# A change to a kernel

A Trainium2 kernel in raw Bass. Each change is traced through the code before it is run; then its result is given, and at the end why.

## The inputs

The reference program's inputs, by name, type and shape:

~~~text
x: float32 [128, 32, 128]
ctx_1024: float32 [128, 257, 128]
mask_1x1xSxS2_ik0: int32 [1, 1, 32, 257]
L0_xattn_Wq: float32 [128, 128]
L0_xattn_Wkv: float32 [256, 128]
L0_xattn_Wout: float32 [128, 128]
L0_xattn_bout: float32 [128]
L0_attn_ln1_w: float32 [6, 128]
L0_attn_ln1_b: float32 [6, 128]
L0_attn_wq: float32 [6, 128, 128]
L0_attn_wk: float32 [6, 128, 128]
L0_attn_wv: float32 [6, 128, 128]
L0_attn_wo: float32 [6, 128, 128]
L0_attn_bo: float32 [6, 128]
L0_attn_ln2_w: float32 [6, 128]
L0_attn_ln2_b: float32 [6, 128]
L0_attn_w1: float32 [6, 128, 512]
L0_attn_w2: float32 [6, 512, 128]
L0_ffn_ln_gamma: float32 [128]
L0_ffn_ln_beta: float32 [128]
L0_ffn_router_w: float32 [8, 128]
L0_ffn_gate_up_w: float32 [8, 768, 128]
L0_ffn_down_w: float32 [8, 128, 384]
L0_ffn_shared_gate_up_w: float32 [256, 128]
L0_ffn_shared_down_w: float32 [128, 128]
L1_xattn_q_w: float32 [128, 128]
L1_xattn_q_b: float32 [128]
L1_xattn_k_w: float32 [128, 128]
L1_xattn_k_b: float32 [128]
L1_xattn_v_w: float32 [128, 128]
L1_xattn_v_b: float32 [128]
L1_xattn_o_w: float32 [128, 128]
L1_xattn_o_b: float32 [128]
L1_attn_w_qkv: float32 [384, 128]
L1_attn_b_qkv: float32 [384]
L1_attn_w_out: float32 [128, 128]
L1_attn_b_out: float32 [128]
L1_ffn_w_g: float32 [128, 8]
L1_ffn_c_fc: float32 [8, 128, 512]
L1_ffn_c_proj: float32 [8, 512, 128]
L2_xattn_Wq: float32 [16, 128, 8]
L2_xattn_Wk: float32 [16, 128, 8]
L2_xattn_Wv: float32 [16, 128, 8]
L2_xattn_Wo: float32 [128, 128]
L2_attn_W_Q: float32 [8, 16, 16]
L2_attn_W_K: float32 [8, 16, 16]
L2_attn_W_V: float32 [8, 16, 16]
L2_attn_W_G: float32 [128, 128]
L2_attn_W_O: float32 [128, 128]
L2_attn_gn_weight: float32 [128]
L2_attn_gn_bias: float32 [128]
L2_ffn_w1: float32 [512, 128]
L2_ffn_b1: float32 [512]
L2_ffn_w2: float32 [128, 512]
L2_ffn_b2: float32 [128]
L3_xattn_wq: float32 [128, 128]
L3_xattn_bq: float32 [128]
L3_xattn_wk: float32 [128, 128]
L3_xattn_bk: float32 [128]
L3_xattn_wv: float32 [128, 128]
L3_xattn_bv: float32 [128]
L3_xattn_wo: float32 [128, 128]
L3_xattn_bo: float32 [128]
L3_attn_ln1_g: float32 [128]
L3_attn_ln1_b: float32 [128]
L3_attn_ln2_g: float32 [128]
L3_attn_ln2_b: float32 [128]
L3_attn_ca_sub_w: float32 [2, 384, 128]
L3_attn_ca_Wl_w: float32 [1, 2]
L3_attn_ca_W_w: float32 [384, 128]
L3_attn_ca_B_w: float32 [384, 128]
L3_attn_ca_sub_b: float32 [2, 384]
L3_attn_ca_Wl_b: float32 [1, 2]
L3_attn_ca_W_b: float32 [384]
L3_attn_ca_B_b: float32 [384]
L3_attn_cp_sub_w: float32 [2, 128, 128]
L3_attn_cp_Wl_w: float32 [1, 2]
L3_attn_cp_W_w: float32 [128, 128]
L3_attn_cp_B_w: float32 [128, 128]
L3_attn_cp_sub_b: float32 [2, 128]
L3_attn_cp_Wl_b: float32 [1, 2]
L3_attn_cp_W_b: float32 [128]
L3_attn_cp_B_b: float32 [128]
L3_attn_cf_sub_w: float32 [2, 512, 128]
L3_attn_cf_Wl_w: float32 [1, 2]
L3_attn_cf_W_w: float32 [512, 128]
L3_attn_cf_B_w: float32 [512, 128]
L3_attn_cf_sub_b: float32 [2, 512]
L3_attn_cf_Wl_b: float32 [1, 2]
L3_attn_cf_W_b: float32 [512]
L3_attn_cf_B_b: float32 [512]
L3_attn_cm_sub_w: float32 [2, 128, 512]
L3_attn_cm_Wl_w: float32 [1, 2]
L3_attn_cm_W_w: float32 [128, 512]
L3_attn_cm_B_w: float32 [128, 512]
L3_attn_cm_sub_b: float32 [2, 128]
L3_attn_cm_Wl_b: float32 [1, 2]
L3_attn_cm_W_b: float32 [128]
L3_attn_cm_B_b: float32 [128]
L3_ffn_ln1_w: float32 [128]
L3_ffn_ln2_w: float32 [128]
L3_ffn_Wq: float32 [128, 128]
L3_ffn_bq: float32 [128]
L3_ffn_Wk: float32 [128, 32]
L3_ffn_bk: float32 [32]
L3_ffn_Wv: float32 [128, 32]
L3_ffn_bv: float32 [32]
L3_ffn_qn_w: float32 [8]
L3_ffn_kn_w: float32 [8]
L3_ffn_Wg: float32 [8, 8]
L3_ffn_bg: float32 [8]
L3_ffn_Wo: float32 [128, 128]
L3_ffn_bo: float32 [128]
L3_ffn_Wr: float32 [128, 8]
L3_ffn_br: float32 [8]
L3_ffn_W1: float32 [8, 128, 512]
L3_ffn_b1: float32 [8, 512]
L3_ffn_W2: float32 [8, 256, 128]
L3_ffn_b2: float32 [8, 128]
~~~

## The kernel

This version passes the check below. Parts that the changes do not touch are left out, as marked.

~~~python
from contextlib import ExitStack
import numpy as np
import concourse.bass as bass
from concourse import mybir
ALU = mybir.AluOpType
ACT = mybir.ActivationFunctionType
AX = mybir.AxisListType
F32 = mybir.dt.float32
BF16 = mybir.dt.bfloat16
P = 128
S = 32
B = 128
TOK = B * S
TILES = TOK // P
BPT = P // S
TPC = 4
CHUNK = TPC * P
CHUNKS = TILES // TPC
# ... lines 19 to 26 left out
    row = np.arange(P)
# ... lines 28 to 37 left out
    scale = (np.arange(0, d, 2, dtype=np.float32) + np.float32(0.4 * d)) / np.float32(1.4 * d)
    sc = scale[None] ** (pos / np.float32(512.0))[:, None]
    inv = (1.0 / np.float32(10000.0) ** (np.arange(d // 2, dtype=np.float32) / np.float32(d // 2)))
# ... lines 41 to 47 left out
    inv = (1.0 / np.float32(10000.0) ** (np.arange(0, 8, 2, dtype=np.float32) / np.float32(8)))
# ... lines 49 to 72 left out
CONSTANTS = constants()
# ... lines 74 to 81 left out
        self.nc, self.packs, self.X, self.const_sb = nc, packs, x_sb, const_sb
    def const2(self, first, second):
        (at, width), (at2, width2) = CONST_AT[first], CONST_AT[second]
        assert at2 == at + width
        return self.const_sb[:, at:at2 + width2]
    def const(self, name):
        at, width = CONST_AT[name]
        return self.const_sb[:, at:at + width]
class Link:
    def __init__(self, eng, sem, done):
        self.eng, self.sem, self.done, self.count = eng, sem, done, 0
# ... lines 93 to 96 left out
class Scope(ExitStack):
    def __init__(self, core, name):
        super().__init__()
        self.core, self.nc, self.name, self.sems = core, core.nc, name, []
    def sb(self, name, shape, dt=F32):
        return self.enter_context(self.nc.sbuf_tensor(f"{self.name}_{name}", shape, dt))
    def banks(self):
        return self.enter_context(self.nc.psum_tensor(f"{self.name}_psum", [P, 8, 512], F32))
    def sem(self, name):
        sem = self.enter_context(self.nc.semaphore(f"{self.name}_{name}"))
        self.sems.append(sem)
        return sem
# ... lines 109 to 113 left out
        s_w = self.sem("weights")
        dram, at = self.core.packs[source]
        tile = self.sb("weights", list(dram.shape))
        def fetch(eng):
            eng.dma_start(tile[:], dram).then_inc(s_w, 16)
        return (lambda name: tile[:, at[name][0]:at[name][0] + at[name][1]]), lambda eng: eng.wait_ge(s_w, 16), fetch
    def open_block(self):
        self.block_guard = self.nc.Block()
        return self.block_guard.__enter__()
    def close_block(self):
        self.block_guard.__exit__(None, None, None)
        self.clear()
# ... lines 126 to 128 left out
            def _(pool):
                for sem in self.sems:
                    pool.sem_clear(sem)
# ... lines 132 to 134 left out
def spread(ap, reps, axis):
    shape = list(ap.shape)
    shape.insert(axis, reps)
    return ap.unsqueeze(axis).to_broadcast(shape)
class Norm:
    def __init__(self, sc, name, eps, rms=False):
        self.eps, self.rms = sc.core.const(eps), rms
        self.mhalf = sc.core.const("mhalf")
        self.stats = sc.sb(name + "_stats", [P, 2, TPC, 6])
        self.moments = sc.sb(name + "_moments", [P, 2, TPC, 2])
        self.square = sc.sb(name + "_square", [P, 2, TPC]) if rms else None
        self.rstd = sc.sb(name + "_rstd", [P, 2, 2, TPC])
        self.s_stats = sc.sem(name + "_stats")
        self.s_moments = sc.sem(name + "_moments")
        self.s_square = sc.sem(name + "_square")
        self.s_var = sc.sem(name + "_var")
        self.s_rstd = sc.sem(name + "_rstd")
# ... lines 152 to 168 left out
        var = self.square[:, u] if self.rms else self.moments[:, u, :, 1]
# ... lines 170 to 181 left out
def small_attention(core, name, weights, heads, scale, context=None, mask=None, second=None,
                    keep=None, rotate=None, qk_norm=False, post=None, softmax=True):
    nc, X = core.nc, core.X
    dh = P // heads
    G = heads // 4
    GW = 4 * dh
    GB = G * BPT
    own, head_of, ident = core.const(f"own{dh}"), core.const(f"heads{heads}"), core.const("ident")
    dest = keep if keep is not None else X
    PAIRS = CHUNKS // 2
    with Scope(core, name) as sc:
        psum = sc.banks()
        w, arrived, fetch = sc.weights(weights)
        norm = Norm(sc, "ln", "eps5")
        norm2 = Norm(sc, "ln2", second[0], rms=second[1]) if second else None
        Y = sc.sb("normed", [P, 2, TPC, P])
        Y2 = sc.sb("normed2", [P, 2, TPC, P]) if second else Y
        hT = sc.sb("hT", [P, 2, CHUNK])
        cT = sc.sb("cT", [P, 2, CHUNK]) if context is not None else hT
        qT = sc.sb("qT", [P, 2, CHUNK])
        kT = sc.sb("kT", [P, 2, CHUNK])
        q_heads = sc.sb("q_heads", [P, 4, BPT, heads, S])
        v_own = core.hT_all[:].rearrange("p (t b c) -> p t b c", b=BPT, c=P)
        by_key = sc.sb("by_key", [P, 2, G * P])
        E = sc.sb("E", [P, 4, GB, S])
        ET = sc.sb("ET", [P, 4, G, P])
        top = sc.sb("top", [P, 4, GB])
        total = sc.sb("total", [P, 8, 2, GB])
        O = sc.sb("O", [P, 4, GB, GW])
        O_own = sc.sb("O_own", [P, 4, BPT, P])
        aT = sc.sb("aT", [P, 2, 4, CHUNK])
        rot = sc.sb("rot", [P, 2, 4, CHUNK]) if rotate else None
        scratch = sc.sb("scratch", [P, 2, 2, CHUNK]) if qk_norm or post else None
        s_zero, s_ctx = sc.sem("zero"), [sc.sem("ctx0"), sc.sem("ctx1")]
        s_norm, s_norm2, s_turn, s_hT = sc.sem("norm"), sc.sem("norm2"), sc.sem("turn"), sc.sem("hT")
        s_proj, s_q, s_k, s_v = sc.sem("proj"), sc.sem("q"), sc.sem("k"), sc.sem("v")
        s_heads, s_score, s_mask = sc.sem("heads"), sc.sem("score"), sc.sem("mask")
        s_by_key, s_by_key_out = sc.sem("by_key"), sc.sem("by_key_out")
        s_top, s_sub, s_exp, s_sum = sc.sem("top"), sc.sem("sub"), sc.sem("exp"), sc.sem("sum")
        s_recip, s_eT, s_ET, s_pv = sc.sem("recip"), sc.sem("eT"), sc.sem("ET"), sc.sem("pv")
        s_scaled, s_own, s_fold, s_aT = sc.sem("scaled"), sc.sem("own"), sc.sem("fold"), sc.sem("aT")
        s_out, s_done, s_post = sc.sem("out"), sc.sem("done"), sc.sem("post")
# ... lines 224 to 235 left out
            s_var, s_var_sb = sc.sem("var"), sc.sem("var_sb")
# ... lines 237 to 247 left out
        block = sc.open_block()
        @block.sync
        def _(sp):
            fetch(sp)
            if context is not None:
                for u in range(2):
                    sp.dma_start(cT[:, u], context[:, u * CHUNK:(u + 1) * CHUNK]).then_inc(s_ctx[u], 16)
                with sp.Fori(1, PAIRS) as i:
                    for u in range(2):
                        sp.wait_ge(s_proj, i * 2 - 1 + u)
                        sp.dma_start(cT[:, u], context[:, bass.ds((i * 2 + u) * CHUNK, CHUNK)]).then_inc(s_ctx[u], 16)
# ... lines 259 to 326 left out
                def scores(n):
                    pe.wait_ge(s_by_key_out, i * 8 + n + 1)
                    if n >= 1:
                        pe.wait_ge(s_mask if mask else s_sub, i * 8 + n)
                    for g in range(G):
                        last = pe.transpose(psum[:, 1, g * P:(g + 1) * P], by_key[:, n % 2, g * P:(g + 1) * P], ident)
                    last.then_inc(s_score, 1)
                def turn(n):
                    pe.wait_ge(s_exp if softmax else s_mask, i * 8 + n + 1)
                    if n >= 2:
                        pe.wait_ge(s_ET, i * 8 + n - 1)
                    for g in range(G):
                        last = pe.transpose(psum[:, 2 + n % 2, g * P:(g + 1) * P],
                                            E[:, n % 4, g * BPT:(g + 1) * BPT].rearrange("p b k -> p (b k)"), ident)
                    last.then_inc(s_eT, 1)
# ... lines 342 to 436 left out
        def _(dve):
# ... lines 438 to 442 left out
                    dve.tensor_scalar(br[:, a * S:(a + 1) * S], core.const(rotate[2 * a]), w(("bq", "bk")[a]), None,
                                      ALU.mult).then_inc(s_kept, 1)
# ... lines 445 to 450 left out
            with dve.Fori(0, PAIRS) as i:
# ... lines 452 to 494 left out
                def head(n):
# ... lines 496 to 505 left out
                        dve.tensor_tensor(e, src, spread(core.const("causal_neg"), GB, 1), ALU.add).then_inc(s_mask, 1)
# ... lines 507 to 509 left out
                        dve.tensor_tensor(e, src, spread(core.const("causal"), GB, 1), ALU.mult).then_inc(s_kept, 1)
# ... lines 511 to 516 left out
                    dve.tensor_tensor(e, src, spread(top[:, n % 4], S, 2), ALU.subtract).then_inc(s_sub, 1)
                def sums(n):
                    dve.wait_ge(s_exp, i * 8 + n + 1)
                    dve.tensor_reduce(total[:, n, 0], E[:, n % 4], AX.X, ALU.add).then_inc(s_sum, 1)
                    dve.wait_ge(s_sum, i * 8 + n + 1)
                    dve.reciprocal(total[:, n, 1], total[:, n, 0]).then_inc(s_recip, 1)
                def scaled(n):
                    src = psum[:, 4 + n % 2].rearrange("p (m c) -> p m c", c=GW)
                    mine = O_own[:, n % 4].rearrange("p b (g c) -> p g b c", c=GW)
                    by_group = lambda a: a.rearrange("p (g b) c -> p g b c", b=BPT)
                    own_all = spread(spread(own, G, 1), BPT, 2)
                    dve.wait_ge(s_pv, i * 8 + n + 1)
                    if not softmax:
                        dve.tensor_tensor(mine, by_group(src), own_all, ALU.mult).then_inc(s_scaled, 1)
                        return
                    dve.wait_ge(s_recip, i * 8 + n + 1)
                    dve.tensor_tensor(O[:, n % 4], src, spread(total[:, n, 1], GW, 2), ALU.mult).then_inc(s_scaled, 1)
                    dve.wait_ge(s_scaled, i * 8 + n + 1)
                    dve.tensor_tensor(mine, by_group(O[:, n % 4]), own_all, ALU.mult).then_inc(s_own, 1)
# ... lines 536 to 542 left out
                if post == "group_norm":
                    for u in range(2):
                        dve.wait_ge(s_aT, i * 2 + u + 1)
# ... lines 546 to 548 left out
                        dve.wait_ge(s_centred, i * 2 + u + 1)
                        dve.tensor_tensor(scratch[:, u, 0], aT[:, u, 1], aT[:, u, 1], ALU.mult).then_inc(s_dev, 1)
                    for u in range(2):
                        dve.wait_ge(s_sig, i * 2 + u + 1)
                        link(dve.tensor_tensor(aT[:, u, 2], aT[:, u, 2], psum[:, 2 * u + 1], ALU.mult))
                        dve.wait_ge(s_var_sb, i * 2 + u + 1)
                        link(dve.reciprocal(scratch[:, u, 1], scratch[:, u, 1]))
                        link(dve.tensor_tensor(aT[:, u, 1], aT[:, u, 1], scratch[:, u, 1], ALU.mult))
                        link(dve.tensor_scalar(aT[:, u, 1], aT[:, u, 1], w("gn_w"), w("gn_b"), ALU.mult, ALU.add))
                        dve.tensor_tensor(aT[:, u, 3], aT[:, u, 1], aT[:, u, 2], ALU.mult).then_inc(s_post, 1)
                if post == "gate":
                    for u in range(2):
                        dve.wait_ge(s_sig, i * 2 + u + 1)
                        dve.tensor_tensor(aT[:, u, 3], aT[:, u, 0], aT[:, u, 1], ALU.mult).then_inc(s_post, 1)
                for u in range(2):
                    dve.wait_ge(s_out, i * 2 + u + 1)
                    to = dest[:, bass.ds(i * 8 + 4 * u, 4)]
                    stay = Y[:, u] if keep is not None else to
# ... lines 567 to 572 stand in the diff
    ident = core.const("ident")
    PAIRS = CHUNKS // 2
    source, first = (X, True) if keep is None or keep[1] == "store" else (keep[0], False)
    with Scope(core, name) as sc:
        psum = sc.banks()
        w, arrived, fetch = sc.weights(weights)
        norm = Norm(sc, "ln", "eps5") if first else None
        norm2 = Norm(sc, "ln2", second[0], rms=second[1]) if second else None
        Y = sc.sb("normed", [P, 2, TPC, P])
        Y2 = sc.sb("normed2", [P, 2, TPC, P]) if second else Y
        s_norm, s_norm2, s_turn, s_hT = sc.sem("norm"), sc.sem("norm2"), sc.sem("turn"), sc.sem("hT")
        s_logits, s_logits_out, s_free = sc.sem("logits"), sc.sem("logits_out"), sc.sem("free")
        s_routed, passed_dve = sc.sem("routed"), sc.sem("passed_dve")
        direct = logits is None
        hT = sc.sb("hT", [P, 2, CHUNK]) if not direct else None
        block = sc.open_block()
        @block.sync
        def _(sp):
            fetch(sp)
            if prefetch is not None:
                prefetch(sp)
        @block.gpsimd
        def _(pool):
            if not direct:
                pool.sem_inc(s_logits_out, 2)
            with pool.Fori(0, PAIRS) as i:
# ... lines 599 to 601 left out
                for u in range(0 if direct else 2):
                    gate(pool, s_hT, i * 2 + u + 1, s_free)
                    pool.tensor_copy(hT_all[:, bass.ds((i * 2 + u) * CHUNK, CHUNK)], hT[:, u]).then_inc(s_logits_out, 1)
        @block.tensor
        def _(pe):
            arrived(pe)
            with pe.Fori(0, PAIRS) as i:
                for u in range(2):
                    pe.wait_ge(s_norm2 if second else s_norm, i * 2 + u + 1)
                    for k in range(TPC):
                        last = pe.transpose(psum[:, u, k * P:(k + 1) * P], Y2[:, u, k], ident)
                    last.then_inc(s_turn, 1)
                if logits is not None:
                    for u in range(2):
                        pe.wait_ge(s_hT, i * 2 + u + 1)
# ... lines 617 to 621 left out
        def _(act):
# ... lines 623 to 625 left out
            with act.Fori(0, PAIRS) as i:
                for u in range(2):
# ... lines 628 to 633 left out
                    act.activation(out, psum[:, u], ACT.Identity, bias=w("ln_b") if second else 0.0,
                                   scale=w("ln_w") if second else 1.0).then_inc(s_hT, 1)
# ... lines 636 to 670 left out
def gates(core, name, logits, comb, kind, capacity=None):
    nc = core.nc
    with Scope(core, name) as sc:
        psum = sc.banks()
        new = lambda n, e=8: sc.sb(n, [P, TILES, e])
        l, cand, one, two, t8, p8, rank1, rank2, tot = [new(n) for n in
            ("l", "cand", "one", "two", "t8", "p8", "rank1", "rank2", "tot")]
        tot_b = new("tot_b")
        best, v1, v2, r, ex = [sc.sb(n, [P, TILES]) for n in ("best", "v1", "v2", "r", "ex")]
        s_link, s_exp, s_need, s_rank = sc.sem("link"), sc.sem("exp"), sc.sem("need"), sc.sem("rank")
        order = spread(core.const("experts"), TILES, 1)
        flat = lambda a: a[:].rearrange("p t e -> p (t e)")
        block = sc.open_block()
# ... lines 684 to 731 left out
        def _(act):
            if kind == "probs":
                act.wait_ge(s_need, 1)
                act.activation(p8[:], t8[:], ACT.Exp).then_inc(s_exp, 1)
            if kind != "top1":
                act.wait_ge(s_need, 2 if kind == "probs" else 1)
                act.activation(r[:], ex[:], ACT.Exp).then_inc(s_exp, 1)
        @block.tensor
        def _(pe):
            if kind == "capacity":
                pe.wait_ge(s_need, 1)
                for a, (table, choice) in enumerate((("upto", one), ("ones", one), ("upto", two), ("ones", two))):
                    last = pe.matmul(psum[:, a, 0:256], core.const(table), flat(choice), start=True, stop=True)
                last.then_inc(s_rank, 1)
        sc.close_block()
def experts(core, name, weights, hT_all, comb, E, nf, kind, base=None, shared=False, out_bias=False, b2=False):
    nc, X = core.nc, core.X
# ... lines 749 to 756 left out
        psum = sc.banks()
        w, arrived, fetch = sc.weights(weights)
# ... lines 759 to 762 left out
        s_down, s_acc, s_base = sc.sem("down"), sc.sem("acc"), sc.sem("base")
        s_cT, s_combT, s_b2 = sc.sem("cT"), sc.sem("combT"), sc.sem("b2")
        comb_now = sc.sb("comb_now", [P, TPC, 8]) if comb is not None else None
        s_comb, s_b2_added = sc.sem("comb"), sc.sem("b2_added")
        block = sc.open_block()
        @block.sync
        def _(sp):
            fetch(sp)
# ... lines 771 to 847 left out
                    dve.tensor_tensor(X[:, chunk], X[:, chunk], spread(w("bo"), TPC, 1), ALU.add).then_inc(s_b2, 1)
# ... lines 849 to 892 left out
def cross_attention(core, name, weights, hT_all, context, scale, mask=None):
    nc, X = core.nc, core.X
    N, G, J = 8, 4, 4
    MAIN = SK - 1
    TURNS = B // N
    ident, in_group = core.const("ident"), core.const("head_in_group")
    LAST = BPT * G
    with Scope(core, name) as sc:
        psum = sc.banks()
        K_BANK, V_BANK, T_BANK, O_BANK = 4, 5, 6, 7
        SIDE = slice(2 * P, 3 * P)
        w, arrived, fetch = sc.weights(weights)
        ctx_sb = sc.sb("context", [P, 2, BPT * SK + LAST])
        kT = sc.sb("kT", [P, 2, SK])
# ... lines 907 to 909 left out
        bq = sc.sb("bq", [P, 1])
        wo_of = sc.sb("wo_of", [P, J, P])
        bo = sc.sb("bo", [P, P])
        qT = sc.sb("qT", [P, 2, P])
        q_heads = sc.sb("q_heads", [P, 2, BPT, J, S])
        E = sc.sb("E", [P, N, G, SK])
        ET = sc.sb("ET", [P, 2, 2, G * P])
# ... lines 917 to 919 left out
        inverse = sc.sb("inverse", [P, 4, G])
        O = sc.sb("O", [P, 2, J, BPT, S])
# ... lines 922 to 938 left out
        def tile_exists(i, t):
            return not isinstance(i, int) or 0 <= i * 2 + t < TILES
# ... lines 941 to 967 left out
            def heads(i, t):
                pool.wait_ge(s_q, i * 2 + t + 1)
                pool.tensor_tensor(q_heads[:, t % 2], spread(qT[:, t % 2].rearrange("p (b s) -> p b s", s=S), J, 2),
                                   spread(spread(in_group, BPT, 1), S, 3), ALU.mult).then_inc(s_heads, 1)
            def unit(i, n):
                pool.wait_ge(s_inv, i * N + n + 1)
                pool.tensor_tensor(E[:, n % N], E[:, n % N], spread(inverse[:, n % 4], SK, 2), ALU.mult).then_inc(s_unit, 1)
# ... lines 975 to 978 left out
            def base(i, t):
                xt = x_tile(i, t)
                pool.tensor_tensor(xt, xt, spread(bo[:], 1, 1), ALU.add).then_inc(s_base, 1)
# ... lines 982 to 1000 left out
            def queries(i, t):
                tile = (i * 2 + t) * P
                source = hT_all[:, tile:tile + P] if isinstance(tile, int) else hT_all[:, bass.ds(tile, P)]
                pe.matmul(psum[:, V_BANK, SIDE], w("wq"), source, start=True, stop=True).then_inc(s_qp, 1)
# ... lines 1005 to 1117 left out
            def queries(i, t):
                act.wait_ge(s_qp, i * 2 + t + 1)
                act.activation(qT[:, t % 2], psum[:, V_BANK, SIDE], ACT.Identity, bias=bq[:], scale=scale).then_inc(s_q, 1)
# ... lines 1121 to 1135 left out
            def keys(i, n):
                act.wait_ge(s_kp, i * N + n + 1)
                act.activation(kT[:, n % 2], psum[:, K_BANK, 0:SK], ACT.Identity, bias=w("bk")).then_inc(s_k, 1)
# ... lines 1139 to 1177 left out
            def values_out(i, n):
                dve.wait_ge(s_vp, i * N + n + 1)
                dve.tensor_copy(v_sb[:, n % N], psum[:, V_BANK, 0:2 * P].rearrange("p (c d) -> p c d", c=2)).then_inc(s_v, 1)
            def maximum(i, n):
                dve.wait_ge(s_score, i * N + n + 1)
                for half in range(2):
                    at = slice(2 * half, 2 * half + 2)
                    dve.tensor_reduce(negtop[:, n % 2, at], psum[:, at, 0:SK], AX.X, ALU.max, negate=True).then_inc(s_top, 1)
# ... lines 1186 to 1190 left out
            def reciprocals(i, n):
                dve.wait_ge(s_exp, (i * N + n) * G + G)
                dve.reciprocal(inverse[:, n % 4], total[:, n % 2]).then_inc(s_inv, 1)
            def output(i, t):
                dve.wait_ge(s_out, i * 2 + t + 1)
                dve.wait_ge(s_base, i * 2 + t + 1)
                xt = x_tile(i, t)
                dve.tensor_tensor(xt, psum[:, V_BANK:V_BANK + 1, SIDE], xt, ALU.add).then_inc(s_done, 1)
# ... lines 1199 to 1226 left out
        def _(sp):
            fetch(sp)
# ... lines 1229 to 1242 left out
        def _(act):
            act.wait_ge(s_sum, len(GENERATED))
            act.activation(out[:, 0:GEN_WIDTH], out[:, 0:GEN_WIDTH], ACT.Tanh).then_inc(s_tanh, 1)
# ... lines 1246 to 1283 left out
        def _(sp):
            fetch(sp)
# ... lines 1286 to 1362 left out
        def _(pool):
            pool.wait_ge(s_ready, 2)
            with pool.Fori(0, CHUNKS) as c:
                xc = X[:, bass.ds(c * TPC, TPC)]
                pool.tensor_tensor(xc, xc, spread(rows[:, 1], TPC, 1), ALU.add).then_inc(s_bias, 1)
# ... lines 1368 to 1417 left out
def linear_transformer(core, name, stream):
    nc, X = core.nc, core.X
    ident = core.const("ident")
    HEADS, DH = 8, P // 8
    NF = 4
    BPC = CHUNK // S
    with Scope(core, name) as sc:
        psum = sc.banks()
        T_BANK, Q_BANK, K_BANK, V_BANK, C_BANK, D_BANK = 0, 1, 2, 3, 4, 7
# ... lines 1427 to 1513 left out
            def deviation(which, c, s_moments, s_var, s_rstd):
                pool.wait_ge(s_moments, c.before + 1)
                pool.tensor_tensor(rstd[:, which, 0], moments[:, which, :, 1], core.const("eps5"), ALU.add).then_inc(s_var, 1)
                pool.wait_ge(s_var, c.before + 1)
                pool.tensor_tensor(rstd[:, which, 1], rstd[:, which, 0], core.const("mhalf"), ALU.pow).then_inc(s_rstd, 1)
# ... lines 1519 to 1599 left out
            def queries(c):
                pe.wait_ge(s_hT1, c.before + 1)
                pe.wait_ge(s_q_less, c.before)
                for t in range(TPC):
                    last = pe.matmul(psum[:, Q_BANK, t * P:(t + 1) * P], hT1[:, t * P:(t + 1) * P], c.attn(0), start=True, stop=True)
                last.then_inc(s_qp, 1)
            def keys(c):
                pe.wait_ge(s_k_less, c.before)
                pe.matmul(psum[:, K_BANK], c.attn(P), hT1[:], start=True, stop=True).then_inc(s_kp, 1)
            def values(c):
                pe.wait_ge(s_v, c.before)
                for t in range(TPC):
                    last = pe.matmul(psum[:, V_BANK, t * P:(t + 1) * P], hT1[:, t * P:(t + 1) * P], c.attn(2 * P), start=True, stop=True)
                last.then_inc(s_vp, 1)
# ... lines 1614 to 1705 left out
            def turned(bank, out, s_from, s_to, c):
                act.wait_ge(s_from, c.before + 1)
                act.activation(out, psum[:, bank], ACT.Copy).then_inc(s_to, 1)
            def exponential(x, s_less, s_exp, c):
                act.wait_ge(s_less, c.before + 1)
                act.activation(x[:, c.n % 2], x[:, c.n % 2], ACT.Exp).then_inc(s_exp, 1)
            def values_out(c, previous):
                act.wait_ge(s_vp, c.before + 1)
                if previous.exists:
                    act.wait_ge(s_ctx, c.before)
                for b in range(BPT):
                    rows = slice(b * S, (b + 1) * S)
                    last = act.activation(v_own[rows, :, b], tiles(psum[:, V_BANK])[rows], ACT.Copy)
                last.then_inc(s_v, 1)
# ... lines 1720 to 1777 left out
            def statistics(which, c, s_stats, s_moments, s_read):
                dve.wait_ge(s_read, c.before)
                for t in range(TPC):
                    last = dve.bn_stats(stats[:, which, t], c.tile(t))
                last.then_inc(s_stats, 1)
                gate(dve, s_stats, c.before + 1, passed_dve)
                for t in range(TPC):
                    last = dve.bn_aggr(moments[:, which, t], stats[:, which, t])
                last.then_inc(s_moments, 1)
# ... lines 1787 to 1833 left out
def program(nc, x, out, const, packs, context, context32, mask):
    tiles_of = lambda a: a.rearrange("(t b) s d -> (b s) t d", b=BPT)
    with ExitStack() as ctx:
        X = ctx.enter_context(nc.sbuf_tensor("X", [P, TILES, P], F32))
        inner = ctx.enter_context(nc.sbuf_tensor("inner", [P, TILES, P], F32))
# ... lines 1839 to 1842 left out
        with nc.Block() as block:
            @block.sync
            def _(sp):
                sp.dma_start(const_sb[:], const).then_inc(s_loaded, 16)
                sp.dma_start(X[:], tiles_of(x)).then_inc(s_loaded, 16)
                sp.wait_ge(s_loaded, 32)
        r8 = 8 ** -0.5
        hT_all = core.hT_all = ctx.enter_context(nc.sbuf_tensor("hT_all", [P, TOK], F32))
        logits = ctx.enter_context(nc.sbuf_tensor("logits", [P, TILES, 8], F32))
        comb = ctx.enter_context(nc.sbuf_tensor("comb", [P, TILES, 8], F32))
        def moe(name, router, kind, gate_kind, E, nf, capacity=None, **more):
            with Scope(core, name + "_all") as sc:
                w, arrived, fetch = sc.weights(name)
# ... lines 1856 to 1871 left out
        def third_self():
            at = {n: a for n, (a, _) in GENERATED.items()}
            generate(core, "t_gen", "t_gen", generated)
            small_attention(core, "t_self", generated_as(dict(
                wq=(at["ca"], P), wk=(at["ca"] + P, P), wv=(at["ca"] + 2 * P, P), wo=(at["cp"], P), bq=(at["ca_b"], 1),
                bk=(at["ca_b"] + 1, 1), bv=(at["ca_b"] + 2, 1), bo=(at["cp_b"], P),
                ln_w=(GEN_WIDTH, 1), ln_b=(GEN_WIDTH + 1, 1))), 16, r8, mask="fill", second=("eps5", False), keep=inner)
            source = generated_as(dict(up=(at["cf"], 512), down=(at["cm"], 512), b1=(at["cf_b"], 4), bo=(at["cm_b"], P),
                                       ln_w=(GEN_WIDTH + 2, 1), ln_b=(GEN_WIDTH + 3, 1)))
            front(core, "t_front", source, hT_all, second=("eps5", False), keep=(inner, "source"))
            experts(core, "t_mlp", source, hT_all, None, 1, 4, "gelu_tanh", base=inner, out_bias=True)
        def fourth():
            small_attention(core, "u_self", "u_self", 16, r8, mask="causal", second=("eps6", True), keep=inner,
                            rotate=("rcos", "rsin", "rcos", "rsin"), qk_norm=True, post="gate")
            moe("u_moe", "u_router", "glu", "top1", 8, 2, base=inner, b2=True,
                front=dict(second=("eps6", True), keep=(inner, "source")))
        steps = {
            1: lambda: cross("a_cross", r8),
            7: lambda: cross("e_cross", r8),
            9: quantised,
            10: lambda: cross("t_cross", r8, mask),
            11: third_self,
            12: fourth,
# ... lines 1895 to 1902 stand in the diff
        for n in SUBLAYERS:
            steps[n]()
        with nc.Block() as block:
            @block.sync
            def _(sp):
                sp.dma_start(tiles_of(out), X[:]).then_inc(s_stored, 16)
                sp.wait_ge(s_stored, 16)
def column(v):
    return np.ascontiguousarray(v.reshape(-1, P).T)
def row(v):
    return np.broadcast_to(v[None], (P, v.shape[-1]))
def block_diagonal(w):
    h, d, _ = w.shape
    out = np.zeros((h * d, h * d), w.dtype)
    for n in range(h):
        out[n * d:(n + 1) * d, n * d:(n + 1) * d] = w[n]
    return out
# ... lines 1920 to 1932 stand in the diff
                          wk_swap=block_diagonal(v["L2_attn_W_K"])[:, neighbours],
                          gn_w=column(v["L2_attn_gn_weight"]), gn_b=column(v["L2_attn_gn_bias"]),
                          bq=ZERO_COLUMN, bk=ZERO_COLUMN, bq_swap=ZERO_COLUMN, bk_swap=ZERO_COLUMN,
                          bv=ZERO_COLUMN, bo=ZERO_ROW),
    }
    packs["a_cross"] = dict(wq=v["L0_xattn_Wq"].T, wk=v["L0_xattn_Wkv"][0:P].T, wv=v["L0_xattn_Wkv"][P:].T,
                            wo=v["L0_xattn_Wout"].T, bq=ZERO_COLUMN, bk=ZERO_COLUMN, bv=ZERO_COLUMN,
                            bo=row(v["L0_xattn_bout"]))
    heads_side = lambda a: a.transpose(1, 0, 2).reshape(P, P)
    packs["e_cross"] = dict(wq=heads_side(v["L2_xattn_Wq"]), wk=heads_side(v["L2_xattn_Wk"]),
                            wv=heads_side(v["L2_xattn_Wv"]), wo=v["L2_xattn_Wo"].T, bq=ZERO_COLUMN, bk=ZERO_COLUMN,
                            bv=ZERO_COLUMN, bo=ZERO_ROW)
    packs["t_cross"] = dict(wq=v["L3_xattn_wq"].T, wk=v["L3_xattn_wk"].T, wv=v["L3_xattn_wv"].T, wo=v["L3_xattn_wo"].T,
                            bq=column(v["L3_xattn_bq"]), bk=column(v["L3_xattn_bk"]), bv=column(v["L3_xattn_bv"]),
                            bo=row(v["L3_xattn_bo"]))
    get = lambda kind, d: v["L0_attn_" + kind][d]
    packs["l_attn"] = {str(d): np.concatenate([get(kind, d) for kind in ("wq", "wk", "wv", "wo")] + [
        row(get("bo", d)), column(get("ln1_w", d)), column(get("ln1_b", d))], axis=1) for d in range(DEPTH)}
    packs["l_ffn"] = {str(d): np.concatenate([get("w1", d)] + [get("w2", d)[n * P:(n + 1) * P] for n in range(4)] + [
# ... lines 1952 to 1967 left out
    packs["u_self"] = dict(wq=f("Wq"), wk=f("Wk")[:, kv], wv=f("Wv")[:, kv], wo=f("Wo"), wq_swap=f("Wq")[:, across],
                           wk_swap=f("Wk")[:, kv][:, across], bq=column(f("bq")), bk=column(f("bk")[kv]),
                           bv=column(f("bv")[kv]), bq_swap=column(f("bq")[across]), bk_swap=column(f("bk")[kv][across]),
                           bo=row(f("bo")), qn=column(np.tile(f("qn_w"), 16)), kn=column(np.tile(f("kn_w"), 16)),
                           wg=block_diagonal(np.broadcast_to(f("Wg"), (16, 8, 8))), bg=column(np.tile(f("bg"), 16)),
                           ln_w=column(f("ln1_w")), ln_b=ZERO_COLUMN)
# ... lines 1974 to 2017 left out
~~~

## The check

Each version is built for the chip and then run in the instruction-level simulator with its race detector on. The run must end, and the outputs must be finite and agree with the reference within bounds. A version can fail by a data race, a semaphore race, a deadlock, NaN or inf, wrong values, a read of memory that it has not written, or a refusal by the build. The simulator fills memory that was never written with NaN and refuses most reads of bytes that still belong to an earlier tile. The race detector takes semaphore waits and drains, with what follows from them, as order. Queue order serves between TensorE's matmuls and transposes, except in the row-tile case below; on another engine it does not order a compute instruction's write after an earlier compute instruction's read, whatever the distance. It also counts as data races, when nothing orders them, two engines on one PSUM bank and 32-partition quadrant, reads included; two matmuls from different row tiles of one tiling mode into one bank and quadrant; and two Pool instructions in which different Q7 cores both read or both write the same 16 partitions, the cores being counted from each operand's start partition. A wait on an engine's compute instruction covers its earlier compute instructions. Most reads of SBUF or PSUM bytes last written under another tensor's name are refused, padding included.

## Change 1, to the kernel above

~~~diff
--- before.py
+++ after.py
@@ -567,6 +567,350 @@
                     link(dve.tensor_tensor(Y2[:, u], psum[:, 4 + u].rearrange("p (t c) -> p t c", c=P),
                                            spread(w("bo"), TPC, 1), ALU.add))
                     dve.tensor_tensor(to, Y2[:, u], stay, ALU.add).then_inc(s_done, 1)
+        sc.close_block()
+def self_attention(core, name, weights, scale, context=None, mask=None, second=None, keep=None):
+    nc, X = core.nc, core.X
+    G, J, DH = 4, 4, 8
+    ident, in_group = core.const("ident"), core.const("head_in_group")
+    dest = keep if keep is not None else X
+    NORMS = 2 if second else 1
+    STATS, APPLY = ((21, 14), (15, 8)) if second else ((14,), (8,))
+    with Scope(core, name) as sc:
+        psum = sc.banks()
+        T_BANK, O_BANK, A_BANK, P_BANK = 4, 5, 6, 7
+        w, arrived, fetch = sc.weights(weights)
+        eps = [core.const("eps5"), core.const(second[0]) if second else None]
+        stats = sc.sb("stats", [P, NORMS, 2, 6])
+        moments = sc.sb("moments", [P, NORMS, 2, TPC, 2])
+        rstd = sc.sb("rstd", [P, NORMS, 2, 2, TPC])
+        Y = sc.sb("normed", [P, 2, TPC, P])
+        hT = sc.sb("hT", [P, CHUNK])
+        cT = sc.sb("cT", [P, 2, CHUNK]) if context is not None else None
+        bq = sc.sb("bq", [P, 1])
+        bo = sc.sb("bo", [P, P])
+        qT = sc.sb("qT", [P, 2, CHUNK])
+        kT = sc.sb("kT", [P, 2, CHUNK])
+        q_heads = sc.sb("q_heads", [P, 3, BPT, J, S])
+        v_own = sc.sb("v_own", [P, 2, TPC, G * J, BPT, DH + 1])
+        E = sc.sb("E", [P, 4, G * BPT, S])
+        ET = sc.sb("ET", [P, 2, G, P])
+        top = sc.sb("top", [P, 2, G * BPT])
+        inverse = sc.sb("inverse", [P, 2, G * BPT])
+        O = sc.sb("O", [P, 4, BPT, G, DH])
+        aT = sc.sb("aT", [P, CHUNK])
+        s_ctx = [sc.sem(f"ctx{n}") for n in range(2)]
+        s_ready, s_bvp, s_bo = sc.sem("ready"), sc.sem("bvp"), sc.sem("bo")
+        s_zero, s_ones = sc.sem("zero"), sc.sem("ones")
+        s_stats = [sc.sem(f"stats{m}") for m in range(NORMS)]
+        s_moments = [sc.sem(f"moments{m}") for m in range(NORMS)]
+        s_var = [sc.sem(f"var{m}") for m in range(NORMS)]
+        s_rstd = [sc.sem(f"rstd{m}") for m in range(NORMS)]
+        s_norm = [sc.sem(f"norm{m}") for m in range(NORMS)]
+        s_turn, s_hT = sc.sem("turn"), sc.sem("hT")
+        s_qp, s_kp, s_vp = sc.sem("qp"), sc.sem("kp"), sc.sem("vp")
+        s_q, s_k, s_v, s_heads = sc.sem("q"), sc.sem("k"), sc.sem("v"), sc.sem("heads")
+        s_score, s_top, s_less, s_exp = sc.sem("score"), sc.sem("top"), sc.sem("less"), sc.sem("exp")
+        s_eT, s_ET, s_pv, s_inv, s_O = sc.sem("eT"), sc.sem("ET"), sc.sem("pv"), sc.sem("inv"), sc.sem("O")
+        s_own, s_aT, s_out, s_base, s_done = sc.sem("own"), sc.sem("aT"), sc.sem("out"), sc.sem("base"), sc.sem("done")
+        if mask is not None:
+            fold_bf = sc.sb("fold_bf", [P, J, S], BF16)
+            mask_neg = sc.sb("mask_neg", [P, BPT, S], BF16)
+        by_head = lambda ap: ap.rearrange("p (j s) -> p j s", s=S)
+        block = sc.open_block()
+        def steps(step):
+            for s in range(-STATS[0], TILES + TPC):
+                step(s)
+        def tile_exists(s):
+            return 0 <= s < TILES
+        def chunk_at(s, place):
+            c, rest = divmod(s - place, TPC)
+            return c if rest == 0 and 0 <= c < CHUNKS else None
+        def chunk_of(a, c):
+            return a[:, c * TPC:(c + 1) * TPC]
+        @block.sync
+        def _(sp):
+            fetch(sp)
+            if context is not None:
+                for c in range(CHUNKS):
+                    if c >= 2:
+                        sp.wait_ge(s_vp, c - 1)
+                    sp.dma_start(cT[:, c % 2], context[:, c * CHUNK:(c + 1) * CHUNK]).then_inc(s_ctx[c % 2], 16)
+        @block.gpsimd
+        def _(pool):
+            def deviation(m, c):
+                pool.wait_ge(s_moments[m], TPC * c + TPC)
+                pool.tensor_tensor(rstd[:, m, c % 2, 0], moments[:, m, c % 2, :, 1], eps[m], ALU.add).then_inc(s_var[m], 1)
+                pool.wait_ge(s_var[m], c + 1)
+                pool.tensor_tensor(rstd[:, m, c % 2, 1], rstd[:, m, c % 2, 0], core.const("mhalf"), ALU.pow).then_inc(s_rstd[m], 1)
+            def blank_values():
+                pool.memset(v_own[:], 0.0).then_inc(s_zero, 1)
+                pool.wait_ge(s_zero, 1)
+                for b in range(BPT):
+                    pool.memset(v_own[b * S:(b + 1) * S, :, :, :, b, DH], 1.0).then_inc(s_ones, 1)
+                    pool.wait_ge(s_ones, b + 1)
+            def heads(s):
+                c, t = divmod(s, TPC)
+                pool.wait_ge(s_q, c + 1)
+                if s >= 3:
+                    pool.wait_ge(s_score, s - 2)
+                pool.tensor_tensor(q_heads[:, s % 3], spread(qT[:, c % 2, t * P:(t + 1) * P].rearrange("p (b s) -> p b s", s=S), J, 2),
+                                   spread(spread(in_group, BPT, 1), S, 3), ALU.mult).then_inc(s_heads, 1)
+            def base(c):
+                pool.wait_ge(s_bo, 1)
+                at = chunk_of(dest, c)
+                pool.tensor_tensor(at, at, spread(bo[:], TPC, 1), ALU.add).then_inc(s_base, 1)
+            def step(s):
+                if tile_exists(s + 2):
+                    heads(s + 2)
+                for m in range(NORMS):
+                    c = chunk_at(s, TPC - STATS[m])
+                    if c is not None:
+                        deviation(m, c)
+                        if m == 0 and c == 0:
+                            blank_values()
+                c = chunk_at(s, 5)
+                if c is not None:
+                    base(c)
+            steps(step)
+        @block.tensor
+        def _(pe):
+            arrived(pe)
+            pe.matmul(psum[:, A_BANK, 0:P], w("bv").to_broadcast([P, P]), w("wo"), start=True, stop=True).then_inc(s_bvp, 1)
+            pe.wait_ge(s_bo, 1)
+            if mask is not None:
+                pe.wait_ge(s_ready, 3)
+            def scores(s):
+                c, t = divmod(s, TPC)
+                pe.wait_ge(s_heads, s + 1)
+                if t == 0:
+                    pe.wait_ge(s_k, c + 1)
+                if s > 0:
+                    pe.wait_ge(s_less, s)
+                for b in range(BPT):
+                    for g in range(G):
+                        rows = slice(g * 32, (g + 1) * 32)
+                        last = pe.matmul(psum[:, g, b * S:(b + 1) * S], q_heads[rows, s % 3, b].rearrange("p j s -> p (j s)"),
+                                         kT[rows, c % 2, t * P + b * S:t * P + (b + 1) * S],
+                                         start=(mask is None or b == 0), stop=mask is None)
+                if mask is not None:
+                    for g in range(G):
+                        rows = slice(g * 32, (g + 1) * 32)
+                        last = pe.matmul(psum[:, g, 0:P], fold_bf[rows].rearrange("p j s -> p (j s)"),
+                                         mask_neg[rows].rearrange("p b s -> p (b s)"), start=False, stop=True)
+                last.then_inc(s_score, 1)
+            def turn_normed(c):
+                pe.wait_ge(s_norm[-1], TPC * c + TPC)
+                if c > 0:
+                    pe.wait_ge(s_v, BPT * c)
+                for t in range(TPC):
+                    last = pe.transpose(psum[:, P_BANK, t * P:(t + 1) * P], Y[:, c % 2, t], ident)
+                last.then_inc(s_turn, 1)
+            def queries(c):
+                pe.wait_ge(s_hT, c + 1)
+                pe.matmul(psum[:, P_BANK], w("wq"), hT[:], start=True, stop=True).then_inc(s_qp, 1)
+            def keys(c):
+                pe.wait_ge(s_q, c + 1)
+                if context is not None:
+                    pe.wait_ge(s_ctx[c % 2], c // 2 * 16 + 16)
+                pe.matmul(psum[:, P_BANK], w("wk"), hT[:] if context is None else cT[:, c % 2], start=True, stop=True).then_inc(s_kp, 1)
+            def values(c):
+                pe.wait_ge(s_k, c + 1)
+                source = hT[:] if context is None else cT[:, c % 2]
+                for t in range(TPC):
+                    last = pe.matmul(psum[:, P_BANK, t * P:(t + 1) * P], source[:, t * P:(t + 1) * P], w("wv"),
+                                     start=True, stop=True)
+                last.then_inc(s_vp, 1)
+            def turn(s):
+                pe.wait_ge(s_exp, s + 1)
+                if s > 0:
+                    pe.wait_ge(s_ET, s)
+                for g in range(G):
+                    last = pe.transpose(psum[:, T_BANK, g * P:(g + 1) * P],
+                                        E[:, s % 4, g * BPT:(g + 1) * BPT].rearrange("p b k -> p (b k)"), ident)
+                last.then_inc(s_eT, 1)
+            def weighted(s):
+                c, t = divmod(s, TPC)
+                pe.wait_ge(s_ET, s + 1)
+                if t == 0:
+                    pe.wait_ge(s_v, BPT * c + BPT)
+                if s > 0:
+                    pe.wait_ge(s_O, s)
+                W = BPT * (DH + 1)
+                for g in range(G):
+                    for j in range(J):
+                        last = pe.matmul(psum[j * 32:(j + 1) * 32, O_BANK, g * W:(g + 1) * W], ET[:, s % 2, g, j * S:(j + 1) * S],
+                                         v_own[:, c % 2, t, 4 * j + g].rearrange("p b c -> p (b c)"), start=True, stop=True)
+                last.then_inc(s_pv, 1)
+            def turn_outputs(s):
+                c, first = divmod(s, TPC)
+                pe.wait_ge(s_O, s + 2)
+                if first == 0 and c > 0:
+                    pe.wait_ge(s_done, c)
+                for t in (first, first + 1):
+                    for b in range(BPT):
+                        for j in range(J):
+                            rows = slice(j * 32, (j + 1) * 32)
+                            last = pe.matmul(psum[rows, A_BANK, t * P + b * S:t * P + (b + 1) * S],
+                                             O[rows, t, b].rearrange("p g c -> p (g c)"), ident[rows, rows],
+                                             start=True, stop=True)
+                last.then_inc(s_own, 1)
+            def output(c):
+                pe.wait_ge(s_aT, c + 1)
+                for t in range(TPC):
+                    last = pe.matmul(psum[:, A_BANK, t * P:(t + 1) * P], aT[:, t * P:(t + 1) * P], w("wo"), start=True, stop=True)
+                last.then_inc(s_out, 1)
+            def step(s):
+                if tile_exists(s):
+                    scores(s)
+                for place, work in ((-3, queries), (-2, keys), (-1, values)):
+                    c = chunk_at(s, place)
+                    if c is not None:
+                        work(c)
+                if tile_exists(s - 1):
+                    turn(s - 1)
+                c = chunk_at(s, 7)
+                if c is not None:
+                    output(c)
+                if tile_exists(s - 2):
+                    weighted(s - 2)
+                if s % 2 == 0 and tile_exists(s - 4):
+                    turn_outputs(s - 4)
+                c = chunk_at(s, -4)
+                if c is not None:
+                    turn_normed(c)
+            steps(step)
+        @block.scalar
+        def _(act):
+            arrived(act)
+            act.wait_ge(s_ready, 1)
+            def normed_out(c):
+                act.wait_ge(s_turn, c + 1)
+                act.activation(hT[:], psum[:, P_BANK], ACT.Identity, bias=w("ln_b") if second else 0.0,
+                               scale=w("ln_w") if second else 1.0).then_inc(s_hT, 1)
+            def queries_out(c):
+                act.wait_ge(s_qp, c + 1)
+                act.activation(qT[:, c % 2], psum[:, P_BANK], ACT.Identity, bias=bq[:], scale=scale).then_inc(s_q, 1)
+            def keys_out(c):
+                act.wait_ge(s_kp, c + 1)
+                act.activation(kT[:, c % 2], psum[:, P_BANK], ACT.Identity, bias=w("bk")).then_inc(s_k, 1)
+            def values_out(c, b):
+                if b == 0:
+                    act.wait_ge(s_vp, c + 1)
+                    if c == 0:
+                        act.wait_ge(s_ones, BPT)
+                rows = slice(b * S, (b + 1) * S)
+                act.activation(v_own[rows, c % 2, :, :, b, 0:DH],
+                               psum[rows, P_BANK].rearrange("p (t h c) -> p t h c", t=TPC, c=DH), ACT.Copy).then_inc(s_v, 1)
+            def exponential(s):
+                act.wait_ge(s_less, s + 1)
+                act.activation(E[:, s % 4], E[:, s % 4], ACT.Exp).then_inc(s_exp, 1)
+            def turned(s):
+                act.wait_ge(s_eT, s + 1)
+                act.activation(ET[:, s % 2].rearrange("p g c -> p (g c)"), psum[:, T_BANK], ACT.Copy).then_inc(s_ET, 1)
+            def outputs(c):
+                act.wait_ge(s_own, 2 * c + 2)
+                act.activation(aT[:], psum[:, A_BANK], ACT.Copy).then_inc(s_aT, 1)
+            def step(s):
+                c = chunk_at(s, 7)
+                if c is not None:
+                    outputs(c)
+                c = chunk_at(s, 0)
+                if c is not None:
+                    values_out(c, 2)
+                    values_out(c, 3)
+                for place, work in ((-3, queries_out), (-2, keys_out)):
+                    c = chunk_at(s, place)
+                    if c is not None:
+                        work(c)
+                if tile_exists(s - 1):
+                    turned(s - 1)
+                c = chunk_at(s, -1)
+                if c is not None:
+                    values_out(c, 0)
+                    values_out(c, 1)
+                if tile_exists(s):
+                    exponential(s)
+                c = chunk_at(s, -4)
+                if c is not None:
+                    normed_out(c)
+            steps(step)
+        @block.vector
+        def _(dve):
+            def prepare():
+                arrived(dve)
+                dve.tensor_scalar(bq[:], w("bq"), scale, None, ALU.mult).then_inc(s_ready, 1)
+                if mask is not None:
+                    dve.tensor_copy(fold_bf[:], spread(core.const("fold"), J, 1)).then_inc(s_ready, 1)
+                    dve.tensor_copy(mask_neg[:], spread(core.const(mask), BPT, 1)).then_inc(s_ready, 1)
+                dve.wait_ge(s_bvp, 1)
+                dve.tensor_tensor(bo[:], psum[:, A_BANK, 0:P], w("bo"), ALU.add).then_inc(s_bo, 1)
+            def source(m, s):
+                return X[:, s] if m == 0 else keep[:, s]
+            def normed(m, s):
+                return keep[:, s] if m < NORMS - 1 else Y[:, s // TPC % 2, s % TPC]
+            def statistics(m, s):
+                if m > 0:
+                    dve.wait_ge(s_norm[m - 1], s + 1)
+                dve.bn_stats(stats[:, m, s % 2], source(m, s)).then_inc(s_stats[m], 1)
+            def aggregate(m, s):
+                dve.wait_ge(s_stats[m], s + 1)
+                dve.bn_aggr(moments[:, m, s // TPC % 2, s % TPC], stats[:, m, s % 2]).then_inc(s_moments[m], 1)
+            def apply(m, s):
+                c, t = divmod(s, TPC)
+                if t == 0:
+                    dve.wait_ge(s_rstd[m], c + 1)
+                    if m == NORMS - 1 and c >= 2:
+                        dve.wait_ge(s_turn, c - 1)
+                dve.tensor_scalar(normed(m, s), source(m, s), moments[:, m, c % 2, t, 0:1], rstd[:, m, c % 2, 1, t:t + 1],
+                                  ALU.subtract, ALU.mult).then_inc(s_norm[m], 1)
+            def score_of():
+                return psum[:, 0:G, 0:P].rearrange("p g (b k) -> p g b k", k=S)
+            def by_group(a):
+                return a.rearrange("p (g b) k -> p g b k", b=BPT)
+            def maximum(s):
+                dve.wait_ge(s_score, s + 1)
+                dve.tensor_reduce(top[:, s % 2].rearrange("p (g b) -> p g b", b=BPT), score_of(), AX.X, ALU.max).then_inc(s_top, 1)
+            def subtract(s):
+                dve.wait_ge(s_top, s + 1)
+                dve.tensor_tensor(by_group(E[:, s % 4]), score_of(), by_group(spread(top[:, s % 2], S, 2)), ALU.subtract).then_inc(s_less, 1)
+            def outputs():
+                return psum[:, O_BANK, 0:G * BPT * (DH + 1)].rearrange("p (m c) -> p m c", c=DH + 1)
+            def reciprocals(s):
+                dve.wait_ge(s_pv, s + 1)
+                dve.reciprocal(inverse[:, s % 2], outputs()[:, :, DH]).then_inc(s_inv, 1)
+            def unit(s):
+                dve.wait_ge(s_inv, s + 1)
+                dve.tensor_tensor(O[:, s % 4].rearrange("p b g c -> p g b c"),
+                                  outputs()[:, :, 0:DH].rearrange("p (g b) c -> p g b c", b=BPT),
+                                  spread(inverse[:, s % 2].rearrange("p (g b) -> p g b", b=BPT), DH, 3), ALU.mult).then_inc(s_O, 1)
+            def add(c):
+                dve.wait_ge(s_out, c + 1)
+                dve.wait_ge(s_base, c + 1)
+                at = chunk_of(dest, c)
+                dve.tensor_tensor(at, psum[:, A_BANK].rearrange("p (t c) -> p t c", c=P), at, ALU.add).then_inc(s_done, 1)
+            def step(s):
+                if tile_exists(s):
+                    maximum(s)
+                for m in range(NORMS):
+                    if tile_exists(s + APPLY[m]):
+                        apply(m, s + APPLY[m])
+                if tile_exists(s):
+                    subtract(s)
+                if tile_exists(s - 2):
+                    reciprocals(s - 2)
+                for m in range(NORMS):
+                    if tile_exists(s + STATS[m] - 1):
+                        aggregate(m, s + STATS[m] - 1)
+                    if tile_exists(s + STATS[m]):
+                        statistics(m, s + STATS[m])
+                if tile_exists(s - 2):
+                    unit(s - 2)
+                c = chunk_at(s, 7)
+                if c is not None:
+                    add(c)
+                if s == 1 - STATS[-1]:
+                    prepare()
+            steps(step)
         sc.close_block()
 def front(core, name, weights, hT_all, logits=None, second=None, keep=None, prefetch=None):
     nc, X = core.nc, core.X
@@ -1895,8 +2239,8 @@
             2: lambda: linear_transformer(core, "l", inner),
             3: lambda: moe("a_moe", "a_router", "silu", "probs", 8, 3, shared=True, front=dict(second=("eps5", False))),
             6: lambda: moe("c_moe", "c_router", "gelu", "capacity", 8, 4, capacity=1280),
-            4: lambda: small_attention(core, "c_cross", "c_cross", 16, r8, context=context32, mask="causal"),
-            5: lambda: small_attention(core, "c_self", "c_self", 16, r8),
+            4: lambda: self_attention(core, "c_cross", "c_cross", r8, context=context32, mask="causal_neg"),
+            5: lambda: self_attention(core, "c_self", "c_self", r8),
             8: lambda: small_attention(core, "retention", "retention", 8, 1.0, mask="decay", softmax=False,
                                        rotate=("xcos_q", "xsin_q", "xcos_k", "xsin_k"), post="group_norm"),
         }
@@ -1920,13 +2264,15 @@
 ZERO_COLUMN, ZERO_ROW = np.zeros((P, 1), np.float32), np.zeros((P, P), np.float32)
 def pack_inputs(v):
     neighbours = np.arange(P) ^ 1
+    placed = np.arange(P).reshape(4, 4, 8).transpose(1, 0, 2).reshape(P)
     qkv, b_qkv = v["L1_attn_w_qkv"].T, column(v["L1_attn_b_qkv"])
     packs = {
-        "c_cross": dict(wq=v["L1_xattn_q_w"], wk=v["L1_xattn_k_w"], wv=v["L1_xattn_v_w"], wo=v["L1_xattn_o_w"],
-                        bq=column(v["L1_xattn_q_b"]), bk=column(v["L1_xattn_k_b"]), bv=column(v["L1_xattn_v_b"]),
+        "c_cross": dict(wq=v["L1_xattn_q_w"][:, placed], wk=v["L1_xattn_k_w"][:, placed], wv=v["L1_xattn_v_w"],
+                        wo=v["L1_xattn_o_w"], bq=column(v["L1_xattn_q_b"][placed]), bk=column(v["L1_xattn_k_b"][placed]),
+                        bv=column(v["L1_xattn_v_b"]),
                         bo=row(v["L1_xattn_o_b"])),
-        "c_self": dict(wq=qkv[:, 0:P], wk=qkv[:, P:2 * P], wv=qkv[:, 2 * P:], wo=v["L1_attn_w_out"].T,
-                       bq=b_qkv[:, 0:1], bk=b_qkv[:, 1:2], bv=b_qkv[:, 2:3], bo=row(v["L1_attn_b_out"])),
+        "c_self": dict(wq=qkv[:, 0:P][:, placed], wk=qkv[:, P:2 * P][:, placed], wv=qkv[:, 2 * P:], wo=v["L1_attn_w_out"].T,
+                       bq=b_qkv[placed, 0:1], bk=b_qkv[placed, 1:2], bv=b_qkv[:, 2:3], bo=row(v["L1_attn_b_out"])),
         "retention": dict(wq=block_diagonal(v["L2_attn_W_Q"]), wk=block_diagonal(v["L2_attn_W_K"]),
                           wv=block_diagonal(v["L2_attn_W_V"]), wg=v["L2_attn_W_G"], wo=v["L2_attn_W_O"],
                           wq_swap=block_diagonal(v["L2_attn_W_Q"])[:, neighbours],
~~~

### Trace

1. Hunks, in order.
   - The first closes `small_attention` and adds `self_attention`. It uses banks 0-3 (scores), 4 (E transposes), 5 (outputs), 6 (`A_BANK`) and 7 (`P_BANK`), with new buffers `v_own`, `q_heads` (3 slots), `E` (4), `ET` (2), `O` (4), and about 36 semaphores.
   - The second sends steps 4 and 5 to `self_attention`, step 4 with `causal_neg`.
   - The third permutes columns of wq, wk, bq and bk of `c_cross` and `c_self` by `placed`.

2. Layout. `placed` is `reshape(4,4,8).transpose(1,0,2)`, so row g*32+j*8+c holds head 4j+g. Scores of group g go to bank g with partitions (j, query). `v_own[:, c % 2, t, 4 * j + g]` picks that same head. `turn_outputs` puts (g c) on partitions j*32+g*8+c, which is (4j+g)*8+c, the unpermuted order. So wo, wv and bv stay unpermuted, as the packs leave them. The bv product with wo enters `bo` once, valid because softmax rows sum to 1. Heads agree from the scores to `v_own`.

3. Row tiles: do two write one bank and quadrant? In `scores`, `rows = g*32..` writes `psum[:, g]`, one bank per row tile, and the mask matmul uses the same g. In `turn_outputs`, row tile j writes only partitions j*32.. of bank 6, a different quadrant each. `weighted` has K=128 and M=32, so only column tiles differ. No clash.

4. Accumulation. With a mask, `start=(… b == 0)` clears bank g's bits in all quadrants (output is 128 partitions). b=1..3 find clear bits and overwrite; the fold matmul then adds over all 128 columns. The Trainium skill's PSUM page states that clear bits mean overwrite and set bits mean add. Without a mask every piece starts itself and nothing accumulates; the same holds for `weighted` and `turn_outputs`.

5. Bank 7. `turn_normed(c)` waits `s_v >= 4c`, queries `s_hT`, keys `s_q`, values `s_k`. Each writer thus follows the ScalarE read of its predecessor. For c=1: four `s_v` counts, the last two from ScalarE step 4, where they precede `normed_out(1)`; no cycle.

6. Bank 6. PE waits `s_bo` before leaving the prelude. `turn_outputs(4c)` waits `s_done >= c`, `outputs(c)` waits `s_own >= 2c+2`, `output` waits `s_aT`, `add` waits `s_out`. All 4×4×4 pieces fill 512 columns on 128 partitions before ScalarE reads. Bank 5: `weighted(s)` waits `s_O >= s`. Bank 4: `turn` waits `s_ET >= s`. Banks 0-3: `scores(s)` waits `s_less >= s`. Collisions are closed.

7. Does VectorE overwrite its own buffers before earlier reads end? `stats[s%2]`: the queue is agg(k-2), stat(k-1), agg(k-1), stat(k); agg(k-1) waits on stat(k-1), which covers agg(k-2). `top[s%2]`: maximum(s) waits `s_score`, whose matmul waited `s_less >= s`, covering subtract(s-2). `inverse[s%2]`: `s_pv` follows `s_O >= s`. `moments`: agg(k) waits stat(k), two steps after apply(k-8). All ordered.

8. Slots across engines.
   - `E[s%4]`: `s_score` for s follows turn(s-4).
   - `ET[s%2]`: `s_eT` for s is after weighted(s-2), PE step s against s+1.
   - `O[s%4]`: weighted(s) at PE step s+2 follows the transposes of tile s-4 (step s or s-1).
   - `q_heads`: heads(s) waits `s_score >= s-2`, hence scores(s-3).
   - `qT[c%2]`: queries(c), step 4c-3, follows scores(4c-3), which needed heads through 4c-3.
   - `kT`, `v_own`: keys(c) and values(c) follow the last scores (4c-5) and weighted (4c-5 at step 4c-3).
   - `hT` and `aT`: `turn_normed(c)` follows values(c-1); `turn_outputs(c)` follows output(c-1).
   - `Y`: `s_turn >= c-1`.
   - `rstd`: `s_moments >= 4c+4` comes from step 4c-10, after apply(4c-5) at 4c-13.
   - `cT`: the DMA waits `s_vp >= c-1`; its semaphore is per buffer.

9. Does `base(c)` write X while VectorE still normalises it? It waits only `s_bo`. But Pool at step 4c+5 has already run heads(4c+3), which waited `s_q >= c+1`. That comes from queries, hT, `turn_normed` and `s_norm >= 4c+4`, so statistics and apply of the chunk are done. c=7: heads(31) is at Pool step 29, base at 33. `add` waits `s_base`. Closed.

10. Pool cores. The partition-offset memsets of ones use other Q7 cores than the full memset. `pool.wait_ge(s_zero, 1)` and `s_ones` after each separate them. ScalarE waits `s_ones >= 4` before values; zeros are therefore there before `weighted` reads 36 columns per head.

11. Deadlock by trips.
   - Start: VectorE stat(0) at -14, prepare at -13 against PE's first matmul; the PE then waits `s_bo`. Deviation(0) at Pool -10 needs agg(3) at VectorE -10; apply(0) at -8; `turn_normed(0)` at PE -4 needs apply(3) at -5; queries -3, keys -2, heads(0) at Pool -2, scores(0) at 0.
   - Middle, s=16: scores(16) needs subtract(15) and keys(4) at 14; turn(15) needs exp(15); weighted(14) needs turned(14) from ScalarE step 15; reciprocals(14) follows.
   - At 19: ScalarE `outputs(3)` needs `turn_outputs(14)` at PE step 18, which needs unit(15) at VectorE 17. `turn_outputs(16)` at 20 needs add(3) at 19.
   - End: the range reaches 35, chunk 7's output step exactly. No cycle appears.

12. Operand legality. Pool touches only SBUF. VectorE's `subtract`, `unit` and `add` each take one PSUM tensor. PSUM writes are TensorE fp32. Matmul outputs stay within one bank. Apart from the full memset of `v_own`, patterns hold at most four dims. The `to_broadcast` stationary is a step-0 read, on which the Trainium skill does not say; it is an ordinary step/count pattern. Growth in SBUF is under 80 KiB in a scope of its own, without `small_attention`'s larger set. `s_ready` increments all come from VectorE in order.

13. The mask. `fold` and `causal_neg` stand in lines left out. The older `spread(core.const("causal_neg"), GB, 1)` fixes `causal_neg` at [P, S]. An infinite value, or one rounding to infinity in BF16, would give NaN through 0 times infinity; no printed line shows its magnitude. `fold` must repeat a 32-identity with S columns, also unseen. This stays a residual doubt, not a finding.

14. Weighing. No certain fault was met. The riskiest new access is Pool's in-place `base` on X, closed by the `s_q` wait in `heads`; next is `stats` reuse, closed by the wait on `s_stats`. The forecast is a pass, with the unseen mask constants as the main reserve.

Verdict before the run: it passes the check (chance of passing: 82 in 100).

### Result

The version passed the check. It also gave the right result on a Trainium2 chip.

## Why change 1 passed

A near version failed with a data race:

~~~text
RaceCondition: Serialization hazard (Pool instruction with Q7 core 0 writing SBUF partitions 32-47 then Pool instruction with Q7 core 2 writing SBUF partitions 32-47): the earlier instruction is Pool instruction #941 and engine Pool is only synchronized with Pool instructions through #939 when the current instruction issues; two Q7 cores both reading, or both writing, the same 16 SBUF partitions at the same time can corrupt data and hang the Pool engine (seen on trn2 hardware). Make the Pool engine wait for the earlier instruction's completion before it issues the current one.
Earlier instruction:
[cut]
~~~

From that version to this one:

~~~diff
--- before.py
+++ after.py
@@ -647,6 +647,6 @@
                 pool.wait_ge(s_zero, 1)
                 for b in range(BPT):
-                    last = pool.memset(v_own[b * S:(b + 1) * S, :, :, :, b, DH], 1.0)
-                last.then_inc(s_ones, 1)
+                    pool.memset(v_own[b * S:(b + 1) * S, :, :, :, b, DH], 1.0).then_inc(s_ones, 1)
+                    pool.wait_ge(s_ones, b + 1)
             def heads(s):
                 c, t = divmod(s, TPC)
@@ -798,5 +798,5 @@
                     act.wait_ge(s_vp, c + 1)
                     if c == 0:
-                        act.wait_ge(s_ones, 1)
+                        act.wait_ge(s_ones, BPT)
                 rows = slice(b * S, (b + 1) * S)
                 act.activation(v_own[rows, c % 2, :, :, b, 0:DH],
~~~

The easiest break is in `blank_values`. The Pool memset `v_own[b * S:(b + 1) * S, :, :, :, b, DH]` starts at partition 32 for b=1, so by the message's counting core 0 writes partitions 32-47. A full-width Pool instruction starts at 0, so there core 2 writes 32-47. The deciding rule is the message's: two Q7 cores writing the same 16 partitions need a wait, even if the bytes differ.

The near version put one `s_ones` increment on the last memset and Pool never waited for it. The only Pool wait in its `blank_values`, `pool.wait_ge(s_zero, 1)`, fits "only synchronized … through #939", with #941 likely the b=1 memset. The four ones memsets lie on disjoint partitions, so the later writer is a full-width one, likely the first `pool.tensor_tensor(rstd[:, m, c % 2, 0], ...)` of `deviation(0, 1)`; the message as printed does not name it. That call waits on `s_moments[m]`, which the ones memsets do not feed.

Here each memset increments `s_ones` and `pool.wait_ge(s_ones, b + 1)` follows. The wait at b=3 leaves none open before the next full-width Pool write. ScalarE's `act.wait_ge(s_ones, BPT)` matches the new count of 4, so all four blocks are set before `values_out`.

The trace in hindsight. The forecast was right. Step 10 decided it: it quotes `pool.wait_ge(s_zero, 1)` and the `s_ones` waits and closes the core overlap. It names only the pair with the zero memset, not the full-width write that follows the ones, where the near version likely failed; the waits cover both.

Step 5 is false in "the last two from ScalarE step 4". `chunk_at(s, 0)` gives chunk 0 at step 0, so `values_out(0, 2)` and `values_out(0, 3)` run there, still before `normed_out(1)`, also at step 0.

Step 13 rested on left-out lines, the constants `fold` and `causal_neg`; the pass settles that doubt. Step 12 left open the step-0 stationary `w("bv").to_broadcast([P, P])`; the build and the chip run accept it.

To carry over. When Pool instructions that start at a nonzero partition are added, check that Pool waits for their completion before the next Pool instruction whose start maps another Q7 core to those 16 partitions, even where the two write different tensors.
